# A change to a kernel

A Trainium2 kernel in raw Bass. Each change is traced through the code before it is run; then its result is given, and at the end why.

## The inputs

From the reference program:

~~~python
kernel_name = 'mk_gps_d2_gnn_r32_340c74'
~~~

The reference program's inputs, by name, type and shape:

~~~text
x: float32 [3125, 256]
src: int32 [50000]
dst: int32 [50000]
edge_attr_2: float32 [50000, 2]
edge_weight: float32 [50000]
L0_gnn_weight: float32 [256, 256]
L0_gnn_bias: float32 [256]
L0_mix_t: float32 [4]
L0_mix_w_qkv: float32 [256, 384]
L0_mix_mem_kv: float32 [2, 4, 32, 4]
L0_mix_w_out: float32 [128, 256]
L0_mix_b_out: float32 [256]
L0_mix_g_out: float32 [256]
L0_mix_g_pre: float32 [256]
L0_ffn_Wr: float32 [256, 8]
L0_ffn_W1s: float32 [256, 1024]
L0_ffn_b1s: float32 [1024]
L0_ffn_W2s: float32 [1024, 256]
L0_ffn_b2s: float32 [256]
L0_ffn_W1p: float32 [8, 256, 1024]
L0_ffn_b1p: float32 [8, 1024]
L0_ffn_W2p: float32 [8, 1024, 256]
L0_ffn_b2p: float32 [8, 256]
L1_gnn_W_forward: float32 [64, 256]
L1_gnn_W_reverse: float32 [64, 256]
L1_gnn_attn_forward: float32 [1, 4, 64]
L1_mix_Wqkv: float32 [1536, 256]
L1_mix_Wout: float32 [256, 512]
L1_mix_bout: float32 [256]
L1_ffn_W_gat: float32 [256, 16]
L1_ffn_att_src: float32 [4, 4]
L1_ffn_att_dst: float32 [4, 4]
L1_ffn_b_gat: float32 [16]
L1_ffn_ln_gamma: float32 [16]
L1_ffn_ln_beta: float32 [16]
L1_ffn_W1: float32 [4, 256, 512]
L1_ffn_b1: float32 [4, 512]
L1_ffn_W2: float32 [4, 512, 256]
L1_ffn_b2: float32 [4, 256]
L1_ffn_edge_index: int32 [2, 32768]
~~~

## The kernel

This version passes the check below. Parts that the changes do not touch are left out, as marked.

~~~python
import math
from contextlib import ExitStack
import concourse.bass as bass
from concourse import mybir
F32 = mybir.dt.float32
I32 = mybir.dt.int32
BF16 = mybir.dt.bfloat16
ALU = mybir.AluOpType
ACT = mybir.ActivationFunctionType
AX = mybir.AxisListType
ds = bass.ds
P = 128
D = 256
N = 3125
T = -(-N // P)
LAST = N - (T - 1) * P
NP = T * P
KD = D // P
GROUP = 256
# ... lines 20 to 23 left out
EDGES = 50000
# ... lines 25 to 30 left out
    def __init__(self, eng, sem):
        self.eng, self.sem, self.n = eng, sem, 0
    def then(self, ins, extra=0):
        ins.then_inc(self.sem, 1)
        self.n += 1
        self.eng.wait_ge(self.sem, self.n + extra)
class Core:
    def __init__(self, nc, inputs, out):
        self.nc, self.a, self.out = nc, inputs, out
        self.kept = []
        self.spent = []
    def sb(self, ctx, name, shape, dt=F32):
        return ctx.enter_context(self.nc.sbuf_tensor(name, shape, dt))
    def sem(self, ctx, name):
        if any(ctx is k for k in self.kept):
            return ctx.enter_context(self.nc.semaphore(name))
        self.spent.append(self.nc.alloc_semaphore(name=name))
        return self.spent[-1]
# ... lines 49 to 64 left out
    c.bank = ctx.enter_context(nc.psum_tensor("banks", [P, 8, 512], F32))
    c.met = c.sem(ctx, "met")
    c.row_norm = c.sb(ctx, "row_norm", [P, T])
    c.X = c.sb(ctx, "x", [P, T, D])
    c.XT = c.sb(ctx, "xT", [P, T * 260])
    c.xT = c.XT[:, 0:KD * NP].rearrange("p (k n) -> p k n", k=KD)
    c.ident = c.sb(ctx, "ident", [P, P])
    c.before = c.sb(ctx, "before", [P, P])
    c.ones = c.sb(ctx, "ones", [P, 512])
    c.iota = c.sb(ctx, "iota", [P, 512])
    c.part = c.sb(ctx, "part", [P, 1])
# ... lines 76 to 115 left out
class Edges:
    def __init__(self, c, name, count, key, val, payload, ctx, group=GROUP, width=4, rounds=False, head=0):
        self.name, self.key, self.val, self.payload = name, key, val, payload
        self.slot, self.count, self.width = None, count, width
        self.per = key.shape[1]
        self.spare = P * self.per - count
        self.group = group
        self.body_groups = RING * P // group
        self.tiles = slot_tiles(self.count, group)
        self.groups = self.tiles * P // group
        self.head = head
        self.slots = c.nc.dram_tensor(f"slots_{name}", [P * self.tiles + self.per, width], F32, kind="Internal").ap()
        self.group_tile = c.sb(ctx, f"group_tile_{name}", [1, self.groups], I32)
        self.last_round = c.sb(ctx, f"last_round_{name}", [P, T]) if rounds else None
        self.filled = c.sem(ctx, f"slots_filled_{name}")
        self.ranked = c.sem(ctx, f"ranked_{name}")
    def hold_records(self, c, ctx):
        self.rows = c.sb(ctx, f"slot_row_{self.name}", [P, self.per], I32)
        self.rec = c.sb(ctx, f"rec_{self.name}", [P, self.per, self.width])
class Ranking:
    def __init__(self, c, ctx, e, bank):
        J = e.per
        self.c, self.e, self.ps = c, e, bank
        self.key = c.sb(ctx, f"key_{e.name}", [P, J], I32)
        self.val = c.sb(ctx, f"val_{e.name}", [P, J], I32)
        self.hi_i = c.sb(ctx, f"hi_i_{e.name}", [P, J], I32)
        self.hi = c.sb(ctx, f"hi_{e.name}", [P, J])
        self.words = e.payload.shape[1] // J
        self.pay = c.sb(ctx, f"pay_{e.name}", [P, J * self.words])
        self.one_hot = c.sb(ctx, f"in_tile_{e.name}", [P, 2, J])
        self.seen = c.sb(ctx, f"seen_{e.name}", [P, 2, J])
        self.reached = c.sb(ctx, f"reached_{e.name}", [P, T])
        self.pos = c.sb(ctx, f"pos_{e.name}", [P, J])
        self.posf = c.sb(ctx, f"posf_{e.name}", [P, J])
        self.cnt = c.sb(ctx, f"cnt_{e.name}", [P, T])
        self.num_i = c.sb(ctx, f"num_i_{e.name}", [P, T], I32)
        self.num = c.sb(ctx, f"num_{e.name}", [P, T])
        self.upto = c.sb(ctx, f"upto_{e.name}", [P, T])
        self.first = c.sb(ctx, f"first_{e.name}", [P, T])
        self.own = c.sb(ctx, f"upto_own_{e.name}", [T, T])
        self.own_upto = c.sb(ctx, f"upto_column_{e.name}", [T, 1])
        self.past = c.sb(ctx, f"past_tile_{e.name}", [T, e.groups])
        self.fill = c.sb(ctx, f"fill_{e.name}", [P, e.tiles, e.width])
        self.key_in = c.sem(ctx, f"targets_loaded_{e.name}")
        self.loaded = c.sem(ctx, f"edges_loaded_{e.name}")
        self.step = c.sem(ctx, f"rank_step_{e.name}")
        self.counted = c.sem(ctx, f"counted_{e.name}")
        self.summed = c.sem(ctx, f"count_summed_{e.name}")
        self.empty = c.sem(ctx, f"empty_slots_{e.name}")
        self.past_ready = c.sem(ctx, f"past_ready_{e.name}")
        self.past_summed = c.sem(ctx, f"past_summed_{e.name}")
    def load(self, sp):
        e = self.e
        sp.dma_start(self.key[:], e.key).then_inc(self.key_in, 16)
        sp.dma_start(self.val[:], e.val).then_inc(self.loaded, 16)
        sp.dma_start(self.pay[:], e.payload).then_inc(self.loaded, 16)
        sp.wait_ge(self.empty, 1)
        sp.dma_start(e.slots[0:P * e.tiles, :].rearrange("(p t) w -> p (t w)", p=P),
                     self.fill[:].rearrange("p t w -> p (t w)")).then_inc(e.filled, 16)
        sp.wait_ge(e.filled, 16)
# ... lines 176 to 185 left out
        self.ch = Chain(dve, self.step)
        ch = self.ch
# ... lines 188 to 207 left out
        e, ch, words = self.e, self.ch, self.words
# ... lines 209 to 222 left out
    def find(self, dve, buckets, lo, hi, start, keep=False):
        c, ch, cols = self.c, self.ch, slice(lo, hi)
        dve.wait_ge(self.step, ch.n)
        at = ch.n
# ... lines 227 to 251 left out
        ch.n = at + 2 * w
    def rows(self, dve, lo, hi):
        c, e, ch, cols = self.c, self.e, self.ch, slice(lo, hi)
# ... lines 255 to 269 left out
        c, e, ch = self.c, self.e, self.ch
# ... lines 271 to 282 left out
    r, met = Ranking(c, ctx, e, c.bank[:, 0, :]), c.met
# ... lines 284 to 311 left out
    def __init__(self, c, name, key, val, ctx):
        self.name, self.key, self.val = name, key, val
        self.per = key.shape[1]
        self.count = P * self.per
        self.starts = c.nc.dram_tensor(f"starts_{name}", [self.count + NP, START_W], F32, kind="Internal").ap()
        self.states = c.nc.dram_tensor(f"states_{name}", [self.count + P, STATE_W], F32, kind="Internal").ap()
        self.idx = c.sb(ctx, f"source_{name}", [P, self.per], I32)
        self.start_at = c.sb(ctx, f"start_at_{name}", [P, T], I32)
        self.end_at = c.sb(ctx, f"end_at_{name}", [P, T], I32)
        self.from_row = c.sb(ctx, f"from_row_{name}", [P, T])
# ... lines 322 to 326 left out
def sort_stage(c, block, ctx, e, met_n):
    J = e.per
    batches = J // BATCH
    PER_STRIPE = STRIPE // BATCH
    LOOK = 512 // (2 * T)
# ... lines 332 to 352 left out
    upto = c.sb(ctx, "tile_upto", [P, T])
    node = c.sb(ctx, "node_work", [P, 5, T])
    node_i = c.sb(ctx, "node_work_i", [P, 2, T], I32)
    loaded, step, consts, gapped = (c.sem(ctx, f"sort_{k}") for k in ("loaded", "step", "consts", "gapped"))
# ... lines 357 to 361 left out
    met = c.met
# ... lines 363 to 465 left out
    def _(dve):
        ch = Chain(dve, step)
# ... lines 468 to 520 left out
        total = c.bank[:, 5, 0:T]
# ... lines 522 to 530 left out
        full, last, wide, one = (node[:, k, :] for k in range(4))
# ... lines 532 to 551 left out
        for g in range(looks):
            lo, hi = g * LOOK, min(J, (g + 1) * LOOK)
# ... lines 554 to 577 left out
class Placing:
    def __init__(self, c, ctx, e, bank):
        self.e, self.bank = e, bank
        self.iota16 = c.sb(ctx, "iota16", [P, e.per], BF16)
        self.apart = c.sb(ctx, "lanes_apart", [P, 2, BATCH, P], BF16)
        self.lane_hot = c.sb(ctx, "lane_one_hot", [P, 2, BATCH, VALUE_PARTS, P], BF16)
        self.col_hot = c.sb(ctx, "column_one_hot", [P, 2, BATCH, e.per], BF16)
# ... lines 585 to 601 left out
    def lanes(self, act, b):
# ... lines 603 to 610 left out
        for k in range(BATCH):
            j = b * BATCH + k
            for q in range(VALUE_PARTS):
                op = act.activation(self.lane_hot[:, b % 2, k, q, :], self.apart[:, b % 2, k, :], ACT.Relu,
                                    bias=e.value[:, q, j:j + 1], scale=e.minus[:, q, j:j + 1])
# ... lines 616 to 632 left out
def scatter_records(c, block, ctx, e, begin=0, end=None):
    end = e.per if end is None else end
    turns = c.sem(ctx, f"scatter_turns_{e.name}_{begin}")
    moved = [c.sem(ctx, f"records_moved_{e.name}_{begin}_{h}") for h in range(2)]
    @block.gpsimd
    def _(pool):
        pool.wait_ge(e.ranked, 1)
        pool.wait_ge(e.filled, 16)
        for j in range(begin, end):
            h, turn = (j - begin) % RING // HALF, (j - begin) // RING
            if e.head and j == e.head:
                pool.wait_ge(e.ranked, 2)
                pool.sem_inc(turns, 1)
            if turn and (j - begin) % HALF == 0:
                pool.wait_ge(moved[h], 16 * HALF * turn)
                pool.sem_inc(turns, 1)
            pool.indirect_dma_start(e.slots, bass.IndirectOffsetOnAxis(e.rows[:, j:j + 1], 0), e.rec[:, j, :], None)\
                .then_inc(moved[h], 16)
            breathe(c, pool)
        for h in range(2):
            pool.wait_ge(moved[h], 16 * sum((j - begin) % RING // HALF == h for j in range(begin, end)))
def norm_stage(c, block, ctx, name, met_n, first, rows=None):
    X = c.X
    stats = c.sb(ctx, f"stats_{name}", [P, T, 6])
    mv = c.sb(ctx, f"mean_var_{name}", [P, T, 2])
    var = c.sb(ctx, f"var_{name}", [P, T])
    rstd = c.sb(ctx, f"rstd_{name}", [P, T])
    scale = c.sb(ctx, f"scale_{name}", [P, T])
    gain = c.sb(ctx, f"gain_{name}", [P, T])
# ... lines 662 to 668 stand in the diff
    root_ready = c.sem(ctx, f"root_ready_{name}")
    normed = c.sem(ctx, f"normed_{name}")
    turned = c.sem(ctx, f"turned_{name}")
    copied = c.sem(ctx, f"turned_copied_{name}")
    kept = c.sem(ctx, f"residual_kept_{name}")
    met = c.met
    @block.vector
    def _(dve):
        ch = Chain(dve, step)
# ... lines 678 to 681 left out
        for t in range(T):
            dve.bn_aggr(mv[:, t, :], stats[:, t, :]).then_inc(step, 1)
# ... lines 684 to 689 left out
        if first:
# ... lines 691 to 697 left out
            ch.then(dve.reciprocal(scale[:], sd[:]))
            ch.then(dve.tensor_tensor(scale[:], scale[:], rstd[:], ALU.mult))
            ch.then(dve.tensor_scalar(gain[:], rstd[:], 1.0, None, ALU.add))
            ch.then(dve.tensor_tensor(shift[:], rstd[:], mv[:, :, 0], ALU.mult))
        else:
            ch.then(dve.tensor_copy(scale[:], rstd[:]))
        def residual(t):
            dve.wait_ge(normed, t + 1)
# ... lines 706 to 718 stand in the diff
        if first:
            residual(T - 1)
        meet(dve, met, met_n)
    @block.tensor
    def _(pe):
        for t in range(T):
            k = t % ring
            pe.wait_ge(normed, t + 1)
# ... lines 727 to 733 stand in the diff
    def _(act):
        act.wait_ge(var_ready, 1)
        act.activation(sd[:], var[:], ACT.Sqrt).then_inc(root_ready, 1)
# ... lines 737 to 739 left out
        for t in range(T):
            act.wait_ge(turned, t + 1)
            act.copy(c.xT[:, :, t * P:(t + 1) * P], ps[t % ring][:, :, :]).then_inc(copied, 1)
# ... lines 743 to 748 left out
def mix0_stage(c, block, ctx, met_n):
# ... lines 750 to 774 left out
    step = c.sem(ctx, "mix0_step")
# ... lines 776 to 781 left out
    top_ready, top_t, diag_ready, top_bc = (c.sem(ctx, f"k_top_{s}") for s in ("ready", "t", "diag", "bc"))
    k_shift, k_exp, q_shift, q_exp = (c.sem(ctx, s) for s in ("k_shifted", "k_exped", "q_shifted", "q_exped"))
    ctx_ready, ctx_out, mat_ready, mat_out = (c.sem(ctx, s) for s in ("ctx_ready", "ctx_out", "mat_ready", "mat_out"))
    q_ready, q_turned, q_copied, y_ready, y_out = \
        (c.sem(ctx, s) for s in ("q_ready", "q_turned", "q_copied", "y0_ready", "y0_out"))
    ss_ready, ss_root = c.sem(ctx, "ss_ready"), c.sem(ctx, "ss_root")
    met = c.met
    q, k, v = (qkv[:, :, i * HID0:(i + 1) * HID0] for i in range(3))
    @block.sync
    def _(sp):
# ... lines 792 to 795 left out
        for i, name in enumerate(("b_out0", "g_out0", "gnn0_b")):
            sp.dma_start(row[:, i, :], a[name].partition_broadcast(P)).then_inc(in_w, 16)
# ... lines 798 to 807 left out
    def _(pe):
# ... lines 809 to 823 left out
        pe.transpose(c.bank[:, 4, 0:P], k_top[:], c.ident[:]).then_inc(top_t, 1)
        pe.wait_ge(diag_ready, 1)
        pe.matmul(c.bank[:, 5, 0:HID0], c.ones[:, 0:P], k_diag[:], start=True, stop=True).then_inc(top_bc, 1)
# ... lines 827 to 865 left out
    def _(dve):
        ch = Chain(dve, step)
# ... lines 868 to 915 left out
        with dve.Fori(0, T) as t:
            flat = lambda b: b[:, ds(t, 1), :].rearrange("p a d -> p (a d)")
# ... lines 918 to 925 left out
        e.slot = c.sb(ctx, f"slot_{e.name}", [P, e.tiles, e.width])
# ... lines 927 to 938 left out
    at = HALF * h
# ... lines 940 to 957 left out
def sum0_stage(c, block, ctx, e, placing, ranking):
# ... lines 959 to 962 left out
    step = c.sem(ctx, "sources_unpacked")
# ... lines 964 to 1002 left out
    def _(dve):
        ch = Chain(dve, step)
# ... lines 1005 to 1050 left out
        ranking.rows(dve, 0, other.per)
        ranking.tiles(dve)
        placing.unpack(dve, ch)
CHUNK_TILES = 5
CHUNK = CHUNK_TILES * P
# ... lines 1056 to 1061 stand in the diff
    top, best = buf("top", [P, T]), buf("best", [P, T])
    wide = lambda b: b[:].rearrange("p (t o) -> p t o", o=1).to_broadcast(s)
    ch.then(dve.tensor_scalar(rank[:], c.iota[:, 0:n].rearrange("p (o e) -> p o e", o=1).to_broadcast(s),
                              -1.0, float(n), ALU.mult, ALU.add))
    ch.then(dve.tensor_copy(rest[:], logits))
    for turn in range(2):
        ch.then(dve.tensor_reduce(top[:], rest[:], AX.X, ALU.max))
# ... lines 1069 to 1075 stand in the diff
        ch.then(dve.tensor_tensor(pick[:], eq[:], wide(best), ALU.is_equal))
        if turn == 0:
            ch.then(dve.tensor_copy(sel[:], pick[:]))
            ch.then(dve.scalar_tensor_tensor(rest[:].rearrange("p t e -> p (t e)"), pick[:].rearrange("p t e -> p (t e)"),
                                             3.0e38, rest[:].rearrange("p t e -> p (t e)"), ALU.mult, ALU.subtract))
# ... lines 1081 to 1091 stand in the diff
GROUPS0 = up((PAIRS0 + EXPERTS0 * (GROUP - 1)) // GROUP, 2)
SLOTS0 = GROUPS0 * GROUP
def clear_slots0(c, block, ctx, er):
# ... lines 1095 to 1097 left out
    rows = c.slot_x[0:SLOTS0, :].rearrange("(p r) d -> p (r d)", p=P)
    width = SLOTS0 // P * D
    @block.scalar
    def _(act):
        act.wait_ge(zeroed, 1)
        for at in range(0, width, 2048):
            act.dma_start(rows[:, at:at + 2048], zero[:]).then_inc(c.slots_cleared, 16)
        act.dma_start(er.starts[0:er.count, :].rearrange("(p j) w -> p (j w)", p=P), zero[:, 0:er.per * START_W])\
           .then_inc(cleared, 16)
        act.dma_start(er.states[er.count:er.count + P, :], zero[:, 0:STATE_W]).then_inc(cleared, 16)
        act.wait_ge(c.slots_cleared, 16 * (width // 2048))
        act.wait_ge(cleared, 32)
# ... lines 1110 to 1118 stand in the diff
    upto = c.sb(ctx, "taken_upto", s3)
    num_i = c.sb(ctx, "expert_groups_i", [P, n], I32)
    num = c.sb(ctx, "expert_groups", [P, n])
    last = c.sb(ctx, "expert_last", [P, n])
    first = c.sb(ctx, "expert_first", [P, n])
# ... lines 1124 to 1203 stand in the diff
    @block.gpsimd
    def _(pool):
        pool.wait_ge(c.routed, 1)
        pool.wait_ge(c.slots_cleared, 16 * (SLOTS0 // P * D // 2048))
        for t in range(T):
            for k in range(CHOSEN):
                pool.indirect_dma_start(c.slot_x, bass.IndirectOffsetOnAxis(c.slot_to[:, t, k:k + 1], 0),
                                        c.XN[:, t, :], None).then_inc(sent, 16)
                breathe(c, pool)
        pool.wait_ge(sent, 16 * T * CHOSEN)
        pool.sem_inc(c.sent_all, 1)
def fetch_outputs0(c, block, ctx):
# ... lines 1216 to 1220 left out
    def _(pool):
        pool.wait_ge(c.outputs_stored, 1)
        for j in range(T * CHOSEN):
            if j >= RING:
                pool.wait_ge(c.ring_used, j - RING + 1)
                pool.sem_inc(c.ring_turns, 1)
            pool.indirect_dma_start(c.out_ring[:, j % RING, :], None, c.slot_y,
# ... lines 1228 to 1244 stand in the diff
    x_ready = c.sem(ctx, "slot_xT_ready")
    h_ready = c.sem(ctx, "hidden_ready_private")
    h_done = c.sem(ctx, "hidden_gelu_private")
    y_ready = c.sem(ctx, "out_ready_private")
    y_done = c.sem(ctx, "out_biased_private")
    pairs = GROUPS0 // 2
    @block.sync
    def _(sp):
# ... lines 1253 to 1278 stand in the diff
        with sp.Fori(0, pairs - 1) as i:
            step(i, 0, False)
            step(i, 1, False)
# ... lines 1282 to 1288 left out
    def _(pe):
# ... lines 1290 to 1297 left out
        def group(i, b, tail):
            pe.wait_ge(x_ready, i * 2 + b + 3)
            pe.wait_ge(weights_in[b], i * 64 + 64)
            for f in range(FC):
                pe.wait_ge(h_done, i * (2 * FC) + (b * FC + f + 1))
# ... lines 1303 to 1305 left out
                mm.then_inc(h_ready, 1)
            if not (tail and b == 1):
                turn(i + b, 1 - b)
            for j in range(SUB):
                pe.wait_ge(y_done, i * (2 * SUB) + (b * SUB + j + 1))
                for f in range(FC):
                    if j == 0:
                        pe.wait_ge(h_done, i * (2 * FC) + (b * FC + f + 1 + 4))
                    mm = pe.matmul(c.bank[:, 6 + j, 0:D], hid[:, f, j * P:(j + 1) * P], w2[:, b, f, :],
                                   start=f == 0, stop=f == FC - 1)
                mm.then_inc(y_ready, 1)
# ... lines 1317 to 1324 left out
    def _(act):
        act.sem_inc(h_done, 4)
        act.sem_inc(y_ready, 1)
        with act.Fori(0, pairs) as i:
            for b in range(2):
                act.wait_ge(weights_in[b], i * 64 + 64)
                act.wait_ge(y_ready, i * (2 * SUB) + (b * SUB + 1))
                for f in range(FC):
                    act.wait_ge(h_ready, i * (2 * FC) + (b * FC + f + 1))
                    act.activation(hid[:, f, :], c.bank[:, f % 4, 0:GROUP], ACT.Gelu, bias=b1[:, b, f:f + 1])\
                       .then_inc(h_done, 1)
        meet(act, met, met_n)
    @block.vector
    def _(dve):
        dve.sem_inc(x_ready, 2)
        dve.sem_inc(y_done, 2)
        dve.sem_inc(stored[0], 16)
        dve.sem_inc(stored[1], 16)
        def copy_xT(i, b):
            dve.wait_ge(turned, i * 2 + b + 1)
            dve.tensor_copy(xT[:, b, :, :].rearrange("p k n -> p (k n)"), c.bank[:, 4 + b, :]).then_inc(x_ready, 1)
        def group(i, b, tail):
# ... lines 1347 to 1349 left out
            for j in range(SUB):
                dve.wait_ge(y_ready, i * (2 * SUB) + (b * SUB + j + 1 + 1))
                dve.tensor_tensor(y[:, b, j, :], c.bank[:, 6 + j, 0:D], b2[:, b, :], ALU.add).then_inc(y_done, 1)
# ... lines 1353 to 1359 left out
def expert_weights(c, ctx, name, E, F):
    k = min(E, 2)
    w1 = c.sb(ctx, f"w1_{name}", [P, k, KD, F])
    w2 = c.sb(ctx, f"w2_{name}", [P, k, F // P, D])
    b1 = c.sb(ctx, f"b1_{name}", [P, E * F // P])
    b2 = c.sb(ctx, f"b2_{name}", [P, E, D])
    biases = c.sem(ctx, f"biases_loaded_{name}")
    loaded = [c.sem(ctx, f"expert_loaded_{name}_{i}") for i in range(k)]
    return w1, w2, b1, b2, biases, loaded
def load_shared0(c, block, weights):
    w1, w2, b1, b2, biases, loaded = weights
    @block.sync
    def _(sp):
        sp.dma_start(w1[:, 0, :, :], c.a["w1s"].rearrange("(k p) f -> p k f", p=P)).then_inc(loaded[0], 16)
        sp.dma_start(w2[:, 0, :, :], c.a["w2s"].rearrange("(f p) d -> p f d", p=P)).then_inc(loaded[0], 16)
        sp.dma_start(b1[:], c.a["b1_0"][:, EXPERTS0 * FF0 // P:]).then_inc(biases, 16)
        sp.dma_start(b2[:, 0, :], c.a["b2_0"][EXPERTS0 * D:].partition_broadcast(P)).then_inc(biases, 16)
def experts_stage(c, block, ctx, name, met_n, F, experts, b1_rows, b2_rows, gates, weights=None,
                  chunks=None, beside=None):
    E, FC = len(experts), F // P
    begin, end = (0, CHUNKS) if chunks is None else chunks
    nc_, nt = end - begin, (end - begin) * CHUNK_TILES
    w1, w2, b1, b2, biases, loaded = expert_weights(c, ctx, name, E, F) if weights is None else weights
    hid = c.sb(ctx, f"hidden_{name}_{begin}", [P, FC, 2, HALF_CHUNK])
    part = c.sb(ctx, f"expert_out_{name}_{begin}", [P, 2, D])
    h_ready = c.sem(ctx, f"hidden_ready_{name}_{begin}")
    h_done = c.sem(ctx, f"hidden_gelu_{name}_{begin}")
    y_ready = c.sem(ctx, f"out_ready_{name}_{begin}")
    y_done = c.sem(ctx, f"out_added_{name}_{begin}")
    biased = c.sem(ctx, f"out_biased_{name}_{begin}")
    met = c.met
# ... lines 1391 to 1440 left out
        def add(e, tile, x, gate, t):
            dve.wait_ge(y_ready, tile + (e * nt + 1))
            dve.wait_ge(y_done, tile + (e * nt + CHUNK_TILES))
            dve.tensor_tensor(part[:, 0, :], c.bank[:, 4 + t % 4, 0:D], b2[:, e, :], ALU.add)\
                .then_inc(biased, 1)
            dve.wait_ge(biased, tile + (e * nt + 1))
            dve.scalar_tensor_tensor(x, part[:, 0, :], gate, x, ALU.mult, ALU.add).then_inc(y_done, 1)
# ... lines 1448 to 1467 left out
        total = T * CHOSEN
# ... lines 1469 to 1484 left out
MSG = FEAT + HEADS1
# ... lines 1486 to 1498 left out
    rows = c.arena[:, 0:T * 2 * MSG].rearrange("p (t m) -> p t m", m=2 * MSG)
    loaded, folded, copied, ready, out, stored = (c.sem(ctx, f"table1_{k}") for k in
                                                  ("loaded", "folded", "copied", "ready", "evacuated", "stored"))
    met = c.met
# ... lines 1503 to 1549 left out
        at = place[0]
        place[0] += math.prod(shape)
        assert place[0] <= ARENA
        flat = c.arena[:, at:place[0]]
# ... lines 1554 to 1568 left out
    loaded, centred, kv_ready, squared, var_ready, rooted, normed, step = \
        (c.sem(ctx, f"mix1_{k}") for k in ("loaded", "centred", "kv_ready", "squared", "var", "rooted", "normed", "step"))
    kv_used, dots_ready, dots_out, mat_ready, mat_out, mat2_ready, mat2_out, y_ready, y_out = \
        (c.sem(ctx, f"mix1_{k}") for k in ("kv_used", "dots_ready", "dots_out", "mat_ready", "mat_out", "mat2_ready",
                                           "mat2_out", "y_ready", "y_out"))
    met = c.met
# ... lines 1575 to 1637 left out
        ch = Chain(dve, step)
        dve.wait_ge(loaded, 64)
        rows = wkv[:].rearrange("p k (g f) -> p (k g) f", f=FEAT)
# ... lines 1641 to 1705 left out
    top = c.sb(ctx, "score_top", [P, HEADS1])
# ... lines 1707 to 1715 left out
    step = c.sem(ctx, "sum1_step")
    turned_back = c.sem(ctx, "reverse_weighed")
    top_ready, top_t, diag_ready, spread, shifted, exped = \
        (c.sem(ctx, f"score_{k}") for k in ("top", "top_t", "diag", "spread", "shifted", "exped"))
# ... lines 1720 to 1724 left out
    met = c.met
# ... lines 1726 to 1797 left out
        ch = Chain(dve, step)
# ... lines 1799 to 1803 left out
        def wide(col, i, n):
            return e.slot[:, i * RING:(i + 1) * RING, col:col + 1].to_broadcast([P, RING, n])
# ... lines 1806 to 1845 left out
        def weigh(i, h):
            dve.wait_ge(exped, i + 1)
            at, shape = HALF * h, [P, BY_DVE[h], HEADS1, FEAT + 1]
            first = i % ring_rounds * RING + at
            m = c.raw[:, first:first + BY_DVE[h], 0:FEAT + 1].rearrange("p t (o f) -> p t o f", o=1).to_broadcast(shape)
            w = prob[:, i % 2, at:at + BY_DVE[h], :].rearrange("p t (h o) -> p t h o", o=1).to_broadcast(shape)
            dve.tensor_tensor(val[:, at:at + BY_DVE[h], :, :], m, w, ALU.mult).then_inc(val_dve, 1)
# ... lines 1853 to 1927 left out
ROW_G = HID_G + NE1
# ... lines 1929 to 1936 left out
    loaded, ready, step, stored, out, low_ready, low_back = \
        (c.sem(ctx, f"table_g_{k}") for k in ("loaded", "ready", "step", "stored", "out", "low", "low_back"))
    met = c.met
# ... lines 1940 to 1968 left out
        ch = Chain(dve, step)
# ... lines 1970 to 1991 left out
SUMS = NE1 * SUM_W
def attend_stage(c, block, ctx, er, y, b2, b2_in, met_n):
    a, J = c.a, er.per
    cuts = list(zip(SLOT_CUTS[:-1], SLOT_CUTS[1:]))
    wide = max(hi - lo for lo, hi in cuts)
# ... lines 1997 to 2002 left out
        lo = ends_at[0]
# ... lines 2004 to 2007 left out
    agg, part = (node_part(SUMS).rearrange("p (t w) -> p t w", w=SUMS) for _ in range(2))
# ... lines 2009 to 2019 left out
    rows = c.sb(ctx, "source_rows", [P, 2, wide, ROW_G])
    lifted = c.sb(ctx, "source_lifted", [P, NE1, wide])
    top = c.sb(ctx, "running_max", [P, 2, NE1, wide])
# ... lines 2023 to 2034 left out
    FC = FF1 // P
    w1 = c.sb(ctx, "w1_1", [P, 2, KD, FF1])
    w2 = c.sb(ctx, "w2_1", [P, 2, FC, D])
    b1 = c.sb(ctx, "b1_1", [P, EXPERTS1 * FC])
    hid = c.sb(ctx, "hidden_1", [P, FC, 2, HALF_CHUNK])
    b1_in = c.sem(ctx, "b1_loaded_1")
    expert_in = [c.sem(ctx, f"expert_loaded_1_{k}") for k in range(2)]
    h_ready, h_done, y_ready, y_done = (c.sem(ctx, f"expert1_{k}") for k in
                                        ("hidden_ready", "hidden_gelu", "out_ready", "out_kept"))
    step = c.sem(ctx, "attend_step")
# ... lines 2045 to 2048 left out
    args_ready, exped = c.sem(ctx, "edge_args_ready"), c.sem(ctx, "edge_args_exped")
# ... lines 2050 to 2059 left out
    met = c.met
# ... lines 2061 to 2082 left out
        for k, (lo, hi) in enumerate(cuts):
# ... lines 2084 to 2123 left out
        for k, (lo, hi) in enumerate(cuts):
# ... lines 2125 to 2215 left out
    def _(dve):
        ch = Chain(dve, step)
# ... lines 2218 to 2229 left out
        for b, (lo, hi) in enumerate(pieces):
# ... lines 2231 to 2304 left out
        for k, (lo, hi) in enumerate(cuts):
# ... lines 2306 to 2350 left out
        for b, (lo, hi) in enumerate(((0, FIRST), (FIRST, T))):
# ... lines 2352 to 2371 left out
        total, extra = heads(agg), heads(part)
# ... lines 2373 to 2384 left out
def finish_stage(c, block, ctx, y, met_n):
    gated = c.sem(ctx, "experts_gated")
    stored = c.sem(ctx, "stored")
    met = c.met
    groups = [range(lo, min(lo + CHUNK_TILES, T)) for lo in range(0, T, CHUNK_TILES)]
    @block.sync
    def _(sp):
        stores = 0
        for g, tiles in enumerate(groups):
            sp.wait_ge(gated, EXPERTS1 * CHUNK_TILES * (g + 1))
            lo, hi = tiles[0], min(tiles[-1] + 1, T - 1)
# ... lines 2396 to 2407 left out
    def _(dve):
        done = 0
        for tiles in groups:
            for x in range(EXPERTS1):
                for t in tiles:
                    row = y[:, x, t, :].rearrange("p (k d) -> p k d", k=KD) if x < EXPERTS1 - 1 else c.xT[:, :, t * P:(t + 1) * P]
                    into = c.X[:, t, :].rearrange("p (k d) -> p k d", k=KD)
                    if x:
                        dve.wait_ge(gated, done - CHUNK_TILES + 1)
# ... lines 2417 to 2419 left out
def gates1_stage(c, block, ctx, met_n):
# ... lines 2421 to 2424 left out
    step, var_ready, rooted, to_exp, exped = (c.sem(ctx, f"gates1_{k}") for k in
                                              ("step", "var", "rooted", "shifted", "exped"))
    met = c.met
    shape = [P, T, HID_G]
    @block.scalar
    def _(act):
        act.wait_ge(var_ready, 1)
        act.activation(v[:], v[:], ACT.Sqrt).then_inc(rooted, 1)
        act.wait_ge(to_exp, 1)
        act.activation(c.gates1[:], c.gates1[:], ACT.Exp).then_inc(exped, 1)
# ... lines 2435 to 2442 left out
    def _(dve):
        ch = Chain(dve, step)
        s = c.score16[:]
        wide = lambda b: b[:].rearrange("p (t o) -> p t o", o=1).to_broadcast(shape)
# ... lines 2447 to 2464 left out
def build(nc, a, out, upto=4):
    c = Core(nc, a, out)
    c.upto = upto
    with ExitStack() as top:
# ... lines 2469 to 2472 left out
        c.slot_x = nc.dram_tensor("slot_x", [SLOTS0 + CHOSEN * P, D], F32, kind="Internal").ap()
        c.slot_y = nc.dram_tensor("slot_y", [SLOTS0, D], F32, kind="Internal").ap()
        c.slots_cleared = c.sem(top, "slots_cleared")
        e1 = Edges(c, "gnn1", EDGES, a["dst"], a["src"], a["edge_attr_2"], top, rounds=True)
# ... lines 2477 to 2479 left out
        with ExitStack() as l0:
# ... lines 2481 to 2495 left out
            with ExitStack() as s, nc.Block() as block:
                clear_slots0(c, block, s, er)
                load_slots(c, block, s, e0)
                sum0_stage(c, block, s, e0, Placing(c, s, er, c.bank[:, 7, :]), Ranking(c, s, e1, c.bank[:, 6, :]))
            c.clear_spent()
        if c.upto >= 2:
            with ExitStack() as l1:
                c.kept.append(l1)
                m = 4
                with ExitStack() as s, nc.Block() as block:
                    c.group_expert = c.sb(s, "group_expert", [1, GROUPS0], I32)
                    c.XN = c.sb(s, "normed_rows", [P, T, D])
                    c.slot_from = c.sb(s, "slot_from", [P, T, CHOSEN], I32)
                    c.slot_to = c.sb(s, "slot_to", [P, T, CHOSEN], I32)
                    c.gate_of = c.sb(s, "gate_of", [P, T, CHOSEN])
# ... lines 2511 to 2528 stand in the diff
                            stage(st, m)
                c.clear_spent()
                if c.upto >= 3:
# ... lines 2532 to 2556 left out
                if c.upto >= 4:
# ... lines 2558 to 2562 left out
                    b2 = c.sb(l1, "b2_1", [P, EXPERTS1, D])
# ... lines 2564 to 2613 left out
~~~

## The check

Each version is built for the chip and then run in the instruction-level simulator with its race detector on. The run must end, and the outputs must be finite and agree with the reference within bounds. A version can fail by a data race, a semaphore race, a deadlock, NaN or inf, wrong values, a read of memory that it has not written, or a refusal by the build. The simulator fills memory that was never written with NaN and refuses most reads of bytes that still belong to an earlier tile.

## Change 1, to the kernel above

~~~diff
--- before.py
+++ after.py
@@ -662,7 +662,8 @@
     shift = c.sb(ctx, f"shift_{name}", [P, T])
     sd = c.sb(ctx, f"sd_{name}", [P, T])
     ring = 4
-    xn = c.sb(ctx, f"xn_{name}", [P, ring, D])
+    xn = c.sb(ctx, f"xn_{name}", [P, ring, D]) if rows is None else None
+    row_of = lambda t: xn[:, t % ring, :] if rows is None else rows[:, t, :]
     ps = [c.bank[:, k, 0:KD * P].rearrange("p (h n) -> p h n", h=KD) for k in range(ring)]
     step = c.sem(ctx, f"norm_step_{name}")
     var_ready = c.sem(ctx, f"var_ready_{name}")
@@ -706,13 +707,10 @@
             dve.tensor_scalar(X[:, t, :], X[:, t, :], gain[:, t:t + 1], shift[:, t:t + 1], ALU.mult, ALU.subtract)\
                 .then_inc(kept, 1)
         for t in range(T):
-            k = t % ring
-            if t >= ring:
+            if rows is None and t >= ring:
                 dve.wait_ge(turned, t - ring + 1)
-            dve.tensor_scalar(xn[:, k, :], X[:, t, :], mv[:, t, 0:1], scale[:, t:t + 1], ALU.subtract, ALU.mult)\
+            dve.tensor_scalar(row_of(t), X[:, t, :], mv[:, t, 0:1], scale[:, t:t + 1], ALU.subtract, ALU.mult)\
                 .then_inc(normed, 1)
-            if rows is not None:
-                dve.tensor_scalar(rows[:, t, :], X[:, t, :], mv[:, t, 0:1], scale[:, t:t + 1], ALU.subtract, ALU.mult)
             if first:
                 if t >= 1:
                     residual(t - 1)
@@ -727,7 +725,7 @@
             if t >= ring:
                 pe.wait_ge(copied, t - ring + 1)
             for h in range(KD):
-                mm = pe.transpose(ps[k][:, h, :], xn[:, k, h * P:(h + 1) * P], c.ident[:])
+                mm = pe.transpose(ps[k][:, h, :], row_of(t)[:, h * P:(h + 1) * P], c.ident[:])
             mm.then_inc(turned, 1)
         meet(pe, met, met_n)
     @block.scalar
@@ -1056,6 +1054,10 @@
 HALF_CHUNK = CHUNK // 2
 CHUNKS = T // CHUNK_TILES
 def top2_gates(c, dve, ch, ctx, name, logits, n, gates, to_exp, exped):
+    sel, pick, weigh = top2_picks(c, dve, ch, ctx, name, logits, n, gates, to_exp)
+    weigh(exped)
+    return sel, pick
+def top2_picks(c, dve, ch, ctx, name, logits, n, gates, to_exp):
     s = [P, T, n]
     buf = lambda k, shape: c.sb(ctx, f"{k}_{name}", shape)
     rank, rest, eq, pick, sel = (buf(k, s) for k in ("rank", "rest", "equal", "pick", "sel"))
@@ -1069,7 +1071,6 @@
         if turn == 0:
             ch.then(dve.tensor_tensor(gates, logits, wide(top), ALU.subtract))
             dve.sem_inc(to_exp, 1)
-            dve.wait_ge(exped, 1)
         ch.then(dve.tensor_tensor(eq[:], rest[:], wide(top), ALU.is_equal))
         ch.then(dve.tensor_tensor(eq[:], eq[:], rank[:], ALU.mult))
         ch.then(dve.tensor_reduce(best[:], eq[:], AX.X, ALU.max))
@@ -1081,11 +1082,13 @@
             ch.then(dve.tensor_scalar(rest[:], rest[:], -1.0, None, ALU.mult))
         else:
             ch.then(dve.tensor_tensor(sel[:], sel[:], pick[:], ALU.add))
-    ch.then(dve.tensor_tensor(gates, gates, sel[:], ALU.mult))
-    ch.then(dve.tensor_reduce(top[:], gates, AX.X, ALU.add))
-    ch.then(dve.reciprocal(top[:], top[:]))
-    ch.then(dve.tensor_tensor(gates, gates, wide(top), ALU.mult))
-    return sel, pick
+    def weigh(exped):
+        dve.wait_ge(exped, 1)
+        ch.then(dve.tensor_tensor(gates, gates, sel[:], ALU.mult))
+        ch.then(dve.tensor_reduce(top[:], gates, AX.X, ALU.add))
+        ch.then(dve.reciprocal(top[:], top[:]))
+        ch.then(dve.tensor_tensor(gates, gates, wide(top), ALU.mult))
+    return sel, pick, weigh
 EXPERTS0, FF0 = 8, 1024
 CHOSEN = 2
 PAIRS0 = CHOSEN * N
@@ -1110,9 +1113,11 @@
     @block.vector
     def _(dve):
         dve.memset(zero[:], 0.0).then_inc(zeroed, 1)
-def router0_stage(c, block, ctx, met_n):
-    n = EXPERTS0
+def router0_stage(c, block, ctx, shared, private, met_n):
+    n, FC = EXPERTS0, FF0 // P
+    nt = SHARED_FIRST * CHUNK_TILES
     s3 = [P, T, n]
+    w1, w2, b1, b2, biases, shared_in = shared
     wr = c.sb(ctx, "w_router", [P, KD, n])
     gates = c.sb(ctx, "gates0", s3)
     slot = c.sb(ctx, "slot_of", s3)
@@ -1124,80 +1129,140 @@
     real = c.sb(ctx, "real", [P, 2])
     at = c.sb(ctx, "slot_at", [P, T, CHOSEN])
     of = c.sb(ctx, "expert_of", [1, GROUPS0])
-    loaded, ready, to_exp, exped, step, picked, ranked = (
-        c.sem(ctx, f"router_{k}") for k in ("loaded", "logits", "shifted", "exped", "step", "picked", "counted"))
+    second = c.sb(ctx, "second_pick", s3)
+    hid = c.sb(ctx, "hidden_shared", [P, FC, 2, HALF_CHUNK])
+    part = c.sb(ctx, "shared_out", [P, D])
+    loaded, ready, to_exp, exped, step, picked, ranked, sums_read, listed = (
+        c.sem(ctx, f"router_{k}") for k in ("loaded", "logits", "shifted", "exped", "step", "picked", "counted",
+                                            "sums_read", "listed"))
+    h_ready, h_done, y_ready, y_done, biased = (
+        c.sem(ctx, f"shared_{k}") for k in ("hidden_ready", "hidden_gelu", "out_ready", "out_added", "out_biased"))
     met = c.met
     mask = [None]
+    logits, total, earlier = (c.bank[:, b, lo:lo + T * n] for b, lo in ((6, 0), (6, T * n), (7, 0)))
+    by_tile = lambda x: x.rearrange("p (t e) -> p t e", e=n)
     @block.vector
     def _(dve):
         ch = Chain(dve, step)
+        flat = lambda x: x.rearrange("p t e -> p (t e)")
+        def add(tile):
+            dve.wait_ge(y_ready, tile + 1)
+            if tile:
+                dve.wait_ge(y_done, tile)
+            dve.tensor_tensor(part[:], c.bank[:, 4 + tile % 4, 0:D], b2[:, 0, :], ALU.add).then_inc(biased, 1)
+            dve.wait_ge(biased, tile + 1)
+            x = c.X[:, tile, :]
+            dve.tensor_tensor(x, part[:], x, ALU.add).then_inc(y_done, 1)
+        ch.then(dve.tensor_scalar(real[:, 0:1], c.part[:], float(LAST), None, ALU.is_lt))
         dve.wait_ge(ready, 1)
-        sel, pick = top2_gates(c, dve, ch, ctx, "0", c.bank[:, 0, 0:T * n].rearrange("p (t e) -> p t e", e=n), n,
-                               gates[:], to_exp, exped)
+        sel, pick, weigh = top2_picks(c, dve, ch, ctx, "0", by_tile(logits), n, gates[:], to_exp)
         mask[0] = sel
-        ch.then(dve.tensor_scalar(real[:, 0:1], c.part[:], float(LAST), None, ALU.is_lt))
         ch.then(dve.tensor_scalar(sel[:, T - 1, :], sel[:, T - 1, :], real[:, 0:1], None, ALU.mult))
         dve.sem_inc(picked, 1)
+        ch.then(dve.tensor_scalar(pick[:, T - 1, :], pick[:, T - 1, :], real[:, 0:1], None, ALU.mult))
+        ch.then(dve.tensor_tensor(second[:], sel[:], pick[:], ALU.subtract))
+        ch.then(dve.tensor_scalar(real[:, 0:1], real[:, 0:1], -1.0, 1.0, ALU.mult, ALU.add))
         dve.wait_ge(ranked, 1)
-        total = c.bank[:, 1, 0:T * n].rearrange("p (t e) -> p t e", e=n)
         for e in range(n):
-            ch.then(dve.tensor_tensor_scan(upto[:, :, e], c.ones[:, 0:T], total[:, :, e], 0.0, ALU.mult, ALU.add))
+            op = dve.tensor_tensor_scan(upto[:, :, e], c.ones[:, 0:T], by_tile(total)[:, :, e], 0.0, ALU.mult, ALU.add)
+        ch.then(op)
         ch.then(dve.tensor_scalar(num_i[:], upto[:, T - 1, :], float(GROUP - 1), None, ALU.add))
         ch.then(dve.tensor_scalar(num_i[:], num_i[:], GROUP.bit_length() - 1, None, ALU.logical_shift_right))
         ch.then(dve.tensor_copy(num[:], num_i[:]))
         ch.then(dve.tensor_tensor_scan(last[:], c.ones[:, 0:n], num[:], 0.0, ALU.mult, ALU.add))
         ch.then(dve.tensor_tensor(first[:], last[:], num[:], ALU.subtract))
         ch.then(dve.tensor_scalar(first[:], first[:], float(GROUP), None, ALU.mult))
-        ch.then(dve.tensor_tensor(slot[:], upto[:], total, ALU.subtract))
-        ch.then(dve.tensor_tensor(slot[:], slot[:], c.bank[:, 2, 0:T * n].rearrange("p (t e) -> p t e", e=n), ALU.add))
+        ch.then(dve.tensor_tensor(slot[:], upto[:], by_tile(total), ALU.subtract))
+        ch.then(dve.tensor_tensor(slot[:], slot[:], by_tile(earlier), ALU.add))
+        dve.sem_inc(sums_read, 1)
         ch.then(dve.tensor_tensor(slot[:], slot[:],
                                   first[:].rearrange("p (o e) -> p o e", o=1).to_broadcast(s3), ALU.add))
+        for k, mine in ((1, pick), (0, second)):
+            ch.then(dve.tensor_tensor(upto[:], slot[:], mine[:], ALU.mult))
+            ch.then(dve.tensor_reduce(at[:, :, k], upto[:], AX.X, ALU.add))
+        ch.then(dve.tensor_copy(c.slot_from[:], at[:]))
+        for k in range(CHOSEN):
+            ch.then(dve.tensor_scalar(real[:, 1:2], c.part[:], float(SLOTS0 + k * P), real[:, 0:1], ALU.add, ALU.mult))
+            ch.then(dve.tensor_scalar(at[:, T - 1, k:k + 1], at[:, T - 1, k:k + 1], real[:, 1:2], None, ALU.add))
+        ch.then(dve.tensor_copy(c.slot_to[:], at[:]))
+        dve.sem_inc(c.routed, 1)
+        dve.wait_ge(biases, 32)
+        for tile in range(CHUNK_TILES):
+            add(tile)
         ch.then(dve.memset(of[:], 0.0))
         for e in range(n):
             ch.then(dve.scalar_tensor_tensor(of[:], c.iota[0:1, 0:GROUPS0], last[0:1, e:e + 1], of[:],
                                              ALU.is_ge, ALU.add))
         ch.then(dve.tensor_scalar(c.group_expert[:], of[:], float(n - 1), None, ALU.min))
-        ch.then(dve.tensor_scalar(pick[:, T - 1, :], pick[:, T - 1, :], real[:, 0:1], None, ALU.mult))
-        for k in (1, 0):
-            if k == 0:
-                ch.then(dve.tensor_tensor(pick[:], sel[:], pick[:], ALU.subtract))
-            ch.then(dve.tensor_tensor(upto[:], slot[:], pick[:], ALU.mult))
-            ch.then(dve.tensor_reduce(at[:, :, k], upto[:], AX.X, ALU.add))
-            ch.then(dve.tensor_tensor(upto[:], gates[:], pick[:], ALU.mult))
+        dve.sem_inc(listed, 1)
+        weigh(exped)
+        for k, mine in ((1, pick), (0, second)):
+            ch.then(dve.tensor_tensor(upto[:], gates[:], mine[:], ALU.mult))
             ch.then(dve.tensor_reduce(c.gate_of[:, :, k], upto[:], AX.X, ALU.add))
-        ch.then(dve.tensor_copy(c.slot_from[:], at[:]))
-        ch.then(dve.tensor_scalar(real[:, 0:1], real[:, 0:1], -1.0, 1.0, ALU.mult, ALU.add))
-        for k in range(CHOSEN):
-            ch.then(dve.tensor_scalar(real[:, 1:2], c.part[:], float(SLOTS0 + k * P), real[:, 0:1], ALU.add, ALU.mult))
-            ch.then(dve.tensor_scalar(at[:, T - 1, k:k + 1], at[:, T - 1, k:k + 1], real[:, 1:2], None, ALU.add))
-        ch.then(dve.tensor_copy(c.slot_to[:], at[:]))
-        dve.sem_inc(c.routed, 1)
+        for tile in range(CHUNK_TILES, nt):
+            add(tile)
         meet(dve, met, met_n)
     @block.sync
     def _(sp):
         sp.dma_start(wr[:], c.a["router0_w"].rearrange("(k p) n -> p k n", p=P)).then_inc(loaded, 16)
+        sp.wait_ge(listed, 1)
+        private.load(sp, 0, 0)
         meet(sp, met, met_n)
     @block.tensor
     def _(pe):
         pe.wait_ge(loaded, 16)
         for t in range(T):
             for k in range(KD):
-                mm = pe.matmul(c.bank[:, 0, t * n:(t + 1) * n], c.xT[:, k, t * P:(t + 1) * P], wr[:, k, :],
+                mm = pe.matmul(logits[:, t * n:(t + 1) * n], c.xT[:, k, t * P:(t + 1) * P], wr[:, k, :],
                                start=k == 0, stop=k == KD - 1)
         mm.then_inc(ready, 1)
-        pe.wait_ge(picked, 1)
-        sel = mask[0][:].rearrange("p t e -> p (t e)")
-        pe.matmul(c.bank[:, 1, 0:T * n], c.ones[:, 0:P], sel, start=True, stop=True)
-        pe.matmul(c.bank[:, 2, 0:T * n], c.before[:], sel, start=True, stop=True).then_inc(ranked, 1)
+        pe.wait_ge(shared_in[0], 32)
+        for i in range(SHARED_FIRST):
+            for f in range(FC):
+                if i * FC + f >= 2:
+                    pe.wait_ge(h_done, i * FC + f - 1)
+                for half in range(2):
+                    lo = i * CHUNK + half * HALF_CHUNK
+                    for k in range(KD):
+                        mm = pe.matmul(c.bank[:, 2 * (f % 2) + half, 0:HALF_CHUNK], w1[:, 0, k, f * P:(f + 1) * P],
+                                       c.xT[:, k, lo:lo + HALF_CHUNK], start=k == 0, stop=k == KD - 1)
+                mm.then_inc(h_ready, 1)
+            if i == 0:
+                pe.wait_ge(picked, 1)
+                sel = mask[0][:].rearrange("p t e -> p (t e)")
+                pe.matmul(total, c.ones[:, 0:P], sel, start=True, stop=True)
+                pe.matmul(earlier, c.before[:], sel, start=True, stop=True).then_inc(ranked, 1)
+            for t in range(CHUNK_TILES):
+                tile = i * CHUNK_TILES + t
+                if tile == 2:
+                    pe.wait_ge(sums_read, 1)
+                if tile >= 4:
+                    pe.wait_ge(y_done, tile - 3)
+                for f in range(FC):
+                    if t == 0:
+                        pe.wait_ge(h_done, i * FC + f + 1)
+                    mm = pe.matmul(c.bank[:, 4 + tile % 4, 0:D],
+                                   hid[:, f, :, :].rearrange("p a n -> p (a n)")[:, t * P:(t + 1) * P],
+                                   w2[:, 0, f, :], start=f == 0, stop=f == FC - 1)
+                mm.then_inc(y_ready, 1)
         meet(pe, met, met_n)
     @block.scalar
     def _(act):
         act.wait_ge(to_exp, 1)
         act.activation(gates[:], gates[:], ACT.Exp).then_inc(exped, 1)
+        act.wait_ge(biases, 32)
+        for i in range(SHARED_FIRST):
+            if i:
+                act.wait_ge(y_ready, i * CHUNK_TILES)
+            for f in range(FC):
+                act.wait_ge(h_ready, i * FC + f + 1)
+                act.activation(hid[:, f, :, :], c.bank[:, 2 * (f % 2):2 * (f % 2) + 2, 0:HALF_CHUNK], ACT.Gelu,
+                               bias=b1[:, f:f + 1]).then_inc(h_done, 1)
         meet(act, met, met_n)
 HEAD = 64
 PLACED_A_ROUND = 5
 SHARED_FIRST = 3
+SCATTERED_FIRST = 48
 BREATHS = 512
 def send_nodes0(c, block, ctx):
     sent = c.sem(ctx, "nodes_sent")
@@ -1228,17 +1293,31 @@
                                     bass.IndirectOffsetOnAxis(c.slot_from[:, j // CHOSEN, j % CHOSEN:j % CHOSEN + 1], 0))\
                 .then_inc(c.ring_in[j % RING], 16)
             breathe(c, pool)
-def private_experts_stage(c, block, ctx, met_n):
-    a, met, FC, SUB = c.a, c.met, FF0 // P, GROUP // P
-    w1 = c.sb(ctx, "w1_private", [P, 2, KD, FF0])
-    w2 = c.sb(ctx, "w2_private", [P, 2, FC, D])
-    b1 = c.sb(ctx, "b1_private", [P, 2, FC])
-    b2 = c.sb(ctx, "b2_private", [P, 2, D])
+class PrivateWeights:
+    def __init__(self, c, ctx):
+        FC = FF0 // P
+        self.a, self.group_expert = c.a, c.group_expert
+        self.w1 = c.sb(ctx, "w1_private", [P, 2, KD, FF0])
+        self.w2 = c.sb(ctx, "w2_private", [P, 2, FC, D])
+        self.b1 = c.sb(ctx, "b1_private", [P, 2, FC])
+        self.b2 = c.sb(ctx, "b2_private", [P, 2, D])
+        self.loaded = [c.sem(ctx, f"weights_in_{k}") for k in range(2)]
+    def load(self, sp, g, b):
+        a, FC = self.a, FF0 // P
+        e = sp.value_load(self.group_expert[0:1, ds(g, 1)], min_val=0, max_val=EXPERTS0 - 1)
+        sp.dma_start(self.w1[:, b, :, :], a["w1p"][ds(e, 1), :, :].rearrange("e (k p) f -> p (e k) f", p=P))\
+            .then_inc(self.loaded[b], 16)
+        sp.dma_start(self.b1[:, b, :], a["b1_0"][:, ds(e * FC, FC)]).then_inc(self.loaded[b], 16)
+        sp.dma_start(self.b2[:, b, :], a["b2_0"][ds(e * D, D)].partition_broadcast(P)).then_inc(self.loaded[b], 16)
+        sp.dma_start(self.w2[:, b, :, :], a["w2p"][ds(e, 1), :, :].rearrange("e (f p) d -> p (e f) d", p=P))\
+            .then_inc(self.loaded[b], 16)
+def private_experts_stage(c, block, ctx, weights, met_n):
+    met, FC, SUB = c.met, FF0 // P, GROUP // P
+    w1, w2, b1, b2, weights_in = weights.w1, weights.w2, weights.b1, weights.b2, weights.loaded
     rows = c.sb(ctx, "slot_rows", [P, 2, SUB, D])
     xT = c.sb(ctx, "slot_xT", [P, 2, KD, GROUP])
     hid = c.sb(ctx, "hidden_private", [P, FC, GROUP])
     y = c.sb(ctx, "slot_out", [P, 2, SUB, D])
-    weights_in = [c.sem(ctx, f"weights_in_{k}") for k in range(2)]
     rows_in = [c.sem(ctx, f"slot_rows_in_{k}") for k in range(2)]
     stored = [c.sem(ctx, f"slot_out_stored_{k}") for k in range(2)]
     turned = c.sem(ctx, "slot_rows_turned")
@@ -1253,26 +1332,17 @@
         def load_rows(g, b):
             sp.dma_start(rows[:, b, :, :], c.slot_x[ds(g * GROUP, GROUP), :].rearrange("(j p) d -> p j d", p=P))\
                 .then_inc(rows_in[b], 16)
-        def load_weights(g, b):
-            e = sp.value_load(c.group_expert[0:1, ds(g, 1)], min_val=0, max_val=EXPERTS0 - 1)
-            sp.dma_start(w1[:, b, :, :], a["w1p"][ds(e, 1), :, :].rearrange("e (k p) f -> p (e k) f", p=P))\
-                .then_inc(weights_in[b], 16)
-            sp.dma_start(b1[:, b, :], a["b1_0"][:, ds(e * FC, FC)]).then_inc(weights_in[b], 16)
-            sp.dma_start(b2[:, b, :], a["b2_0"][ds(e * D, D)].partition_broadcast(P)).then_inc(weights_in[b], 16)
-            sp.dma_start(w2[:, b, :, :], a["w2p"][ds(e, 1), :, :].rearrange("e (f p) d -> p (e f) d", p=P))\
-                .then_inc(weights_in[b], 16)
         def step(i, b, tail):
             g = i * 2 + b
             if not (tail and b == 1):
                 sp.wait_ge(y_done, i * (2 * SUB) + (b * SUB + 2))
-                load_weights(g + 1, 1 - b)
+                weights.load(sp, g + 1, 1 - b)
             if not tail:
                 sp.wait_ge(turned, g + 1)
                 load_rows(g + 2, b)
             sp.wait_ge(y_done, i * (2 * SUB) + (b + 1) * SUB + 2)
             sp.dma_start(c.slot_y[ds(g * GROUP, GROUP), :].rearrange("(j p) d -> p j d", p=P), y[:, b, :, :])\
                 .then_inc(stored[b], 16)
-        load_weights(0, 0)
         sp.wait_ge(c.sent_all, 1)
         load_rows(0, 0)
         load_rows(1, 1)
@@ -2511,18 +2581,19 @@
                     c.routed = c.sem(s, "routed")
                     c.sent_all = c.sem(s, "all_nodes_sent")
                     c.outputs_stored = c.sem(s, "slot_out_all_stored")
+                    scatter_records(c, block, s, e1, 0, SCATTERED_FIRST)
                     send_nodes0(c, block, s)
-                    scatter_records(c, block, s, e1)
+                    scatter_records(c, block, s, e1, SCATTERED_FIRST)
                     fetch_outputs0(c, block, s)
                     w_shared = expert_weights(c, s, "0", 1, FF0)
                     load_shared0(c, block, w_shared)
+                    w_private = PrivateWeights(c, s)
                     def shared(st, m, chunks, beside):
                         experts_stage(c, block, st, "0", m, FF0, [None], None, None, None,
                                       w_shared, chunks, beside)
                     for stage in (lambda st, m: norm_stage(c, block, st, "1", m, False, c.XN),
-                                  lambda st, m: router0_stage(c, block, st, m),
-                                  lambda st, m: shared(st, m, (0, SHARED_FIRST), None),
-                                  lambda st, m: private_experts_stage(c, block, st, m),
+                                  lambda st, m: router0_stage(c, block, st, w_shared, w_private, m),
+                                  lambda st, m: private_experts_stage(c, block, st, w_private, m),
                                   lambda st, m: shared(st, m, (SHARED_FIRST, CHUNKS), add_fetched0(c))):
                         m += 1
                         with ExitStack() as st:
~~~

### Trace

1. Hunks in order.
 - norm_stage: `xn` exists only when `rows is None`. `row_of(t)` selects `rows[:, t, :]` = c.XN, and PE transposes from it. The second tensor_scalar into `rows` is gone.
 - top2_gates is split into top2_picks plus a closure `weigh(exped)`. The wait on `exped` moves into `weigh`.
 - router0_stage takes `shared, private`. Logits move to bank 6 columns 0..199, total to bank 6 columns 200..399, earlier to bank 7. It gains `second`, `hid`, `part`, and semaphores `sums_read`, `listed` and five `shared_*`. Three shared chunks now run inside it.
 - PrivateWeights holds w1, w2, b1, b2 and `weights_in`. Its load(0,0) moves into the router.
 - build: scatter_records is split at 48, w_private lives in `s`, and the separate shared(0,3) stage is gone.

2. Norm. Does any user still need the `turned` wait? With rows given, tile t has its own slot among 25, so nothing is overwritten and `if rows is None and t >= ring` is right to skip. PE waits `normed, t + 1` before it reads row_of(t). PE still defines `k = t % ring` and waits `copied, t - ring + 1` for its banks. Pool reads c.XN only after `c.routed`, many DVE waits later. This is ordered.

3. Scatter split. First call: j = 0..47, names carry `_0`. Second call: names carry `_48`. Each call ends with waits on both `moved` semaphores at their full counts, and e1 has head=0, so the `ranked, 2` branch is off. The RING and breathe bodies are left out. The calls cover 0..47 and 48..per-1, each column once.

4. PE banks in the router. Logits land in bank 6, then `ready`. Hidden matmuls use banks 2*(f%2)+half, that is 0..3. For i=0, f=2 the wait is h_done>=1, which is the gelu of f=0 on the same banks. For i=1, f=0 it is h_done>=7, the gelu of global index 6. For i=2, f=7 it is h_done>=22, global index 21. All correct. HALF_CHUNK is 320, inside a 512-column bank.

5. Could total or earlier meet a DVE read? `picked` is raised after the chained copies from the logits, so bank 6 is idle when PE writes total. DVE waits `ranked`, placed on the later matmul, and matmuls complete in order. Output tiles 0 and 1 use banks 4 and 5. Tile 2 uses bank 6 after `pe.wait_ge(sums_read, 1)`, and `sums_read` follows the chained reads of total and earlier. Tile 3, in bank 7, comes later on the same engine. No bank conflict.

6. Deadlock? DVE reaches add(0) after `routed`, waiting y_ready 1. PE tile 4 waits y_done>=1, given by add(0). ACT at i=1 waits y_ready>=5, given by tiles 0..4, which need y_done only up to 1. Tile 5 waits y_done>=2, and tile 14 waits y_done>=11. DVE adds 0..4, then `listed`, then `weigh`, then 5..14. ACT does the Exp before any gelu, and Exp needs only `to_exp`. sp waits `listed`, which depends on nothing from sp except loads issued earlier. No cycle appears.

7. The scans: only the last of eight has an increment, through `ch.then(op)`. The next reader takes all eight columns of upto. The Trainium skill describes the Vector queue as strict FIFO and wants a semaphore for a same-engine read-after-write. The last scan's completion follows the seven before it in that FIFO, so the single wait serves.

8. Private weights. `listed` follows the chained write of c.group_expert, so value_load reads final data. Four DMAs give loaded[0] = 64, and PE and ACT wait for 64. Buffer 0 has no earlier reader. Space: w_private adds 16384 + 16384 + 64 + 2048 bytes per partition to the router, beside `hid` of 20480. The RING size and several top-level buffers are left out, so no total can be formed.

9. Values in the router, in DVE order. `real[:,0] = part < LAST`, where LAST = 3125 - 24*128 = 53, so it is 1 for partitions 0..52 and 0 for 53..127. After top2_picks comes `sel[:, T - 1, :] *= real[:, 0:1]`, then the same on `pick`, then `second = sel - pick`. So `pick` is the second choice and `second` the first, matching k=1 and k=0. Later `real` is inverted and SLOTS0 + k*P + part goes to the padded rows. slot_from is copied before that. All are consistent with the old arithmetic.

10. What does the delayed `weigh` see? Its `gates` is exp(logits - top), safe because ACT's write precedes `exped`. Its `top` is scratch by then. Its `sel` is the same buffer that step 9 masked: top2_picks returns `sel`, and the router masks that very tensor. Before the change, the product, sum and reciprocal ran inside top2_gates, ahead of the mask, with two ones in every row.

11. Follow partition 53, tile 24. sel is eight zeros. `gates * sel` gives eight zeros, since exp of a value at most 0 is finite. `tensor_reduce(top, gates, ADD)` gives 0. `dve.reciprocal(top, top)` gives 1/0 = inf. `gates * wide(top)` gives 0 * inf = NaN. This holds for partitions 53..127 on every run.

12. Does anything discard it? `upto = gates * mine` with mine = 0 is NaN * 0 = NaN, and the reduce writes NaN into c.gate_of[53:, 24, k]. No later mask on gates or gate_of stands in the router. The consumer add_fetched0 is left out, but gate_of exists to scale fetched rows, so c.X padding rows are at risk too. The first non-finite value is already the inf in `top`.

13. Other callers of top2_gates: the wrapper calls weigh at once, before any caller can mask sel, so they keep the old order.

14. Weighing. Orders and banks close. The space total stays unformed and is a lesser possibility. Step 11 is certain on every schedule: the masked sel makes a zero sum for the 75 padded rows of the last tile, and its reciprocal is infinite. The forecast is a failure by inf, then NaN.

Verdict before the run: it produces NaN or inf (chance of passing: 8 in 100).

### Result

The version produced NaN or inf.

~~~text
NonfiniteError: top_0 has 600 nonfinite elements, 2.34375%
~~~

## Trying a fix

Steps 10 and 11 found it. `top_0` is `top`; 75 padded rows times 8 experts make the 600 elements, 2.34375% of the 25600 that `wide(top)` spans. The repair must keep a masked zero sum away from the reciprocal, leaving `weigh` delayed.

~~~diff
--- before.py
+++ after.py
@@ -1087,4 +1087,5 @@
         ch.then(dve.tensor_tensor(gates, gates, sel[:], ALU.mult))
         ch.then(dve.tensor_reduce(top[:], gates, AX.X, ALU.add))
+        ch.then(dve.tensor_scalar(top[:], top[:], 1.0e-30, None, ALU.max))
         ch.then(dve.reciprocal(top[:], top[:]))
         ch.then(dve.tensor_tensor(gates, gates, wide(top), ALU.mult))
~~~

A real row keeps its sum of about 1 or more, so its gates do not change. A padded row gets a finite reciprocal of about 1e30, zero gates and zero in `gate_of`, as before the change. The extra instruction is chained, so `step` counts follow. What remains is a second fault in the shared chunks or in left-out consumers; the printed waits give no sign of one. Chance of passing: 85 in 100.

The patched version passed the check.

The run confirms that the zero-sum read is gone and that no second fault showed; the patched version was not run on a chip. The clamp cures the fault: padded rows end with zero gates, real rows are unchanged, and the delayed `weigh` stays. Of the padded values only the zeros in `gate_of` are as before the change: the passing kernel normalised before the mask, so the padded rows of `gates` were not all zero there. It gives up one more chained instruction for every caller, `top2_gates` included, and turns any other empty row silently into zeros. The other place to mend is the router's in-place mask of `sel`.

## Why change 1 failed

A divisor is formed from what its buffers hold when the closure runs, not when it is made, so a mask placed in between reaches it. The passing kernel normalised inside `top2_gates`, while every row of `sel` still held two ones, and masked afterwards.

The rule comes from the code's arithmetic and the message. The same zero sum would arise on a chip, and `gate_of` would then take NaN in padded rows (not run). Whether a real output is harmed depends on left-out lines.

The trace in hindsight. The forecast of the trace was right, by the right cause. Steps 10 and 11 decided it and hold.

The NaN that steps 11 and 12 derive lies past the reported read of `top_0`, so no run showed it. The space doubt of step 8 is settled, since the failing version built and ran. The patched version keeps the bank, semaphore and scatter order of steps 3 to 6, and it passed the simulator.

Step 3 rested on the left-out RING, step 8 on unseen buffers, and step 12 on the left-out `add_fetched0`. Step 7 inferred the completion of eight scans from FIFO order.

To carry over. When a normalisation is deferred into a closure, check each buffer it captures for writes placed between its creation and its call, and compute the divisor for rows that a mask has zeroed.
